# A change to a kernel

A Trainium2 kernel in raw Bass. Each change is traced through the code before it is run; then its result is given, and at the end why.

## The inputs

From the reference program:

~~~python
kernel_name = 'mk_gnn_resnorm_d2_gnn_r8_70e4b8'
~~~

The reference program's inputs, by name, type and shape:

~~~text
x: float32 [12500, 16]
src: int32 [400000]
dst: int32 [400000]
edge_type_8: int32 [400000]
L0_gnn_W1: float32 [8, 16, 16]
L0_gnn_root1: float32 [16, 16]
L0_gnn_b1: float32 [16]
L0_gnn_W2: float32 [8, 16, 16]
L0_gnn_root2: float32 [16, 16]
L0_gnn_b2: float32 [16]
L1_gnn_W1: float32 [64, 32]
L1_gnn_b1: float32 [64]
L1_gnn_W2: float32 [16, 64]
L1_gnn_b2: float32 [16]
~~~

## The kernel

This version passes the check below. Parts that the changes do not touch are left out, as marked.

~~~python
import numpy as np
import concourse.bass as bass
from concourse import mybir
from contextlib import ExitStack
P = 128
N, D, R, E = 12500, 16, 8, 400000
TG = 25
GE = P * TG
NG = E // GE
UNITS = [(0, 13), (13, 25)]
UMAX = 13
W = 128
NB = -(-N // P)
NP = NB * P
NW = NP // W
NACC = NP + W
CB = 7
CN = CB * P
# ... lines 19 to 30 stand in the diff
PER_TABLE = [[len(range(k, b - a, NT)) for k in range(NT)] for a, b in UNITS]
T_GROUP = [sum(p[k] for p in PER_TABLE) for k in range(NT)]
GR = 500 // TG
ROWS = -(-NG // GR)
assert GE * NG == E and NC * CB == NB and NG % 2 == 1
class Chain:
    def __init__(self, eng, sem):
        self.eng, self.sem, self.n = eng, sem, 0
    def do(self, ins):
        ins.then_inc(self.sem, 1)
        self.n += 1
    def wait(self, but=0):
        if self.n > but:
            self.eng.wait_ge(self.sem, self.n - but)
    def restart(self):
        if self.n:
            self.wait()
            self.eng.sem_clear(self.sem)
            self.n = 0
def each_group(eng, body, last=NG):
    with eng.Fori(0, last // 2) as h:
        for b in range(2):
            body(h * 2 + b, b, h)
    if last % 2:
        body(last - 1, 0, last // 2)
def build(nc, x, src, dst, et, l0w1, l0r1, l0b1, l0w2, l0r2, l0b2, l1w1, l1b1, l1w2, l1b2, out):
# ... lines 57 to 61 left out
    with ctx:
        def sb(name, shape, dt=f32):
            return ctx.enter_context(nc.sbuf_tensor(name, shape, dt))
        def sem(name):
            return ctx.enter_context(nc.semaphore(name))
        def sems(tag, names, pairs=""):
            s = {n: sem(f"{tag}_{n}") for n in names.split()}
            s.update({n: [sem(f"{tag}_{n}{k}") for k in range(2)] for n in pairs.split()})
            return s
        def carver(t):
            at = [0]
            def carve(*shape, dt=f32):
                size = int(np.prod(shape))
                words = size if dt != bf16 else -(-size // 2)
                v = t[:, at[0]:at[0] + words]
                at[0] += words
                assert at[0] <= t.shape[1], (at, t.shape)
                if dt != f32:
                    v = v.bitcast(dt)[:, 0:size]
                if len(shape) == 1:
                    return v
                names = "abcd"[:len(shape)]
# ... lines 84 to 90 stand in the diff
        src_i, dst_i, typ_i = (edges[:, k * NG * TG:(k + 1) * NG * TG].bitcast(i32).rearrange("p (g j) -> p g j", j=TG)
                               for k in range(3))
        fields = edges[:, 0:2 * NG * TG].bitcast(bf16).rearrange("p (g j f) -> p g j f", j=TG, f=4)
        LO, BLK, DST, TYP = range(4)
        src_s = edges[:, 2 * NG * TG:3 * NG * TG].bitcast(i32).rearrange("p (g j) -> p g j", j=TG)
        agg = sb("agg", [P, NACC])
        big = sb("big", [P, NACC])
        cnt = big[0:R, :]
        work = sb("work", [P, 6620])
        ident = sb("ident", [P, P])
        iota_w = sb("iota_w", [P, P])
        iota_r = sb("iota_r", [P, R])
        before = sb("before", [P, P])
# ... lines 104 to 109 stand in the diff
        dump = sb("dump", [P, 1])
        first_i = sb("first_i", [1, NG], i32)
        first_f = sb("first_f", [1, NG])
        base_tab = sb("base_tab", [P, NG + NW])
# ... lines 114 to 119 stand in the diff
        x_node = sb("x_node", [P, NB, D])
        wide_node = sb("wide_node", [P, NBS, D])
        h_node = wide_node[:, 0:NB, :]
        deg = sb("deg", [P, NB])
# ... lines 124 to 126 left out
        xs_c = sb("xs_c", [P, CB, D])
        xT_c = sb("xT_c", [ROW, CN])
        red = sb("red", [P, 2])
        red_all = sb("red_all", [P, 2])
# ... lines 131 to 137 stand in the diff
        typ_hot = carve(UMAX, R)
        rel = carve(UMAX)
        lo_hot = carve(TG, P, dt=bf16)
        blk_hot = carve(TG, NB, dt=bf16)
        es = [carve(3, TG, dt=i32) for _ in range(2)]
        lo_i, hi_i, rk_i = (carve(TG, dt=i32) for _ in range(3))
        neg, within, rank = (carve(TG) for _ in range(3))
# ... lines 145 to 153 left out
        carve = carver(big)
# ... lines 155 to 160 left out
        g_hid = [carve(4 * P) for _ in range(2)]
        msum = [carve(UMAX, D) for _ in range(2)]
        idx_o = [carve(UMAX, dt=i32) for _ in range(2)]
        idx_s = [carve(UMAX, dt=i32) for _ in range(2)]
# ... lines 165 to 189 stand in the diff
        ps_E = [bank[3], bank[4]]
        ps_xT = [bank[5], bank[6]]
        ps_o = bank[7]
# ... lines 193 to 200 stand in the diff
            sem(n) for n in "s_red s_redall s_flag s_tick s_vch s_ach".split())
# ... lines 202 to 218 stand in the diff
            return ap.rearrange("(b p) d -> p b d", p=P)
        @block.sync
        def _(sp):
            loads = []
            def load(o, i):
                sp.dma_start(o, i, allow_slow_non_contiguous=True).then_inc(s_loaded, 16)
                loads.append(1)
            sp.dma_start(first_i[0:1, :], dst.rearrange("(o g e) -> o g e", o=1, e=GE)[:, :, 0],
                         allow_slow_non_contiguous=True).then_inc(s_first, 16)
# ... lines 228 to 231 left out
            for k, (w, r, b) in enumerate(((l0w1, l0r1, l0b1), (l0w2, l0r2, l0b2))):
                load(wrel[k][:, :], w.rearrange("r d f -> (r d) f"))
                load(root[k][0:D, :], r)
                load(root[k][D:ROW, :], b.rearrange("(o f) -> o f", o=1))
            w1T = l1w1.rearrange("h k -> k h")
# ... lines 237 to 248 stand in the diff
                    sp.dma_start(o, i.rearrange(groups, p=P, j=TG)).then_inc(s_orig[n], 16)
            sp.wait_ge(s_flag, 1)
            fast = sp.value_load(flag_i[0:1, 0:1], min_val=0, max_val=1)
            with sp.If(fast == 1):
# ... lines 253 to 259 left out
                sp.dma_start(block_table[:, 0:TG], row_i.rearrange("p (g j) -> p g j", j=TG)).then_inc(so["blk"], 16)
# ... lines 261 to 263 left out
            sp.dma_start(blocks(h_table), h_node).then_inc(s_htab, 16)
            sp.wait_ge(s_flag, 2)
            fast2 = sp.value_load(flag_i[0:1, 1:2], min_val=0, max_val=1)
            with sp.If(fast2 == 1):
                sp.sem_inc(s_tick, 1)
# ... lines 269 to 284 stand in the diff
                    sp.dma_start(tab[k].rearrange("p (b d) -> p b d", d=D), blocks(sums[k][0:NP, :])).then_inc(s_sums, 16)
            sp.wait_ge(s_out, 1)
            sp.dma_start(blocks(out[0:(NB - 1) * P, :]), x_node[:, 0:NB - 1, :]).then_inc(s_out, 16)
            sp.dma_start(out[(NB - 1) * P:N, :], x_node[0:N - (NB - 1) * P, NB - 1, :]).then_inc(s_out, 16)
            sp.wait_ge(s_out, 33)
        LOADED = 16 * NLOAD
        @block.gpsimd
        def _(pool):
# ... lines 293 to 308 left out
            def gather(to, table, at):
                return pool.indirect_dma_start(out=to, out_offset=None, in_=table,
                                               in_offset=bass.IndirectOffsetOnAxis(ap=at, axis=0))
            def rows_general(s, table):
                with pool.Fori(0, NG) as g:
                    for u, (a, b) in enumerate(UNITS):
                        pool.wait_ge(s["xfree"][u], g + 1)
                        pool.sem_inc(s_tick, 1)
                        nc.gpsimd.tensor_copy(idx[u][:, 0:b - a], src_i[:, g, a:b]).then_inc(s["idx"], 1)
                        pool.wait_ge(s["idx"], 2 * g + (u + 1))
# ... lines 319 to 325 stand in the diff
                    if indices is None:
                        pool.wait_ge(s["es"][b], 48 * h + 48)
                        pool.sem_inc(s_tick, 1)
                    at = es[b][:, 0, :] if indices is None else indices[:, g, :]
                    nc.gpsimd.tensor_copy(idx[b][:, :], at).then_inc(s["idx"], 1)
# ... lines 331 to 341 stand in the diff
                rows_general(gen[0], x)
            pool.wait_ge(s_flag, 2)
# ... lines 344 to 352 stand in the diff
                pool.wait_ge(s_xtab, 32)
                def gather_unit(u, g):
                    a, b = UNITS[u]
                    pool.wait_ge(gs["xfree"][u], g + 1)
                    pool.sem_inc(s_tick, 1)
                    nc.gpsimd.tensor_copy(idx_s[u], src_i[:, g, a:a + b - a] if b - a == UMAX else src_i[:, g, a - 1:b]
                                          ).then_inc(gs["idx"], 1)
                    nc.gpsimd.tensor_copy(idx_d[u], dst_i[:, g, a:b] if b - a == UMAX else dst_i[:, g, a - 1:b]
                                          ).then_inc(gs["idx"], 1)
                    pool.wait_ge(gs["idx"], 4 * g + (2 * u + 2))
# ... lines 363 to 370 stand in the diff
                    pool.sem_inc(s_tick, 1)
                    pool.wait_ge(gs["idxo"], 2 * g + (u + 1))
                    pool.sem_inc(s_tick, 1)
                    for j in range(b - a):
                        k = j % NT
                        if j >= NT:
                            done = (PER_TABLE[0][k] if u else 0) + j // NT
                            pool.wait_ge(s_table[k], 16 * T_GROUP[k] * g + 16 * done)
                            pool.sem_inc(s_tick, 1)
# ... lines 380 to 394 left out
                for u in range(2):
                    scatter_unit(u, NG - 1)
                    scattered(u, NG - 1)
                pool.sem_inc(s_end, 1)
        @block.vector
# ... lines 400 to 405 stand in the diff
            dve.sem_inc(s_zeroed, 1)
            dve.wait_ge(s_iota, 7)
            band = node_buf[0:R, 0:P]
            ch.do(V.tensor_scalar(before[:, :], ident[:, :], 0.0, None, ALU.is_lt))
# ... lines 410 to 414 left out
            ch.do(V.tensor_scalar(expand[:, :], expand[:, :], 0.0, None, ALU.is_ge))
            dve.wait_ge(s_first, 16)
            ch.do(V.tensor_copy(first_f[0:1, :], first_i[0:1, :]))
            ch.wait()
# ... lines 419 to 435 stand in the diff
            off = work[:, 0:part]
            def flag(k, greatest, extra=None):
# ... lines 438 to 458 left out
            def one_hot(o, values, n, width, grid):
                return V.tensor_tensor(o, values.unsqueeze(2).to_broadcast([P, n, width]),
                                       grid.unsqueeze(1).to_broadcast([P, n, width]), ALU.is_equal)
# ... lines 462 to 464 left out
            def drain(base, count, s_acc, rows, counts):
                dve.wait_ge(s_acc, count)
                acc = agg[0:rows, bass.ds(base, W)]
                ch.do(V.tensor_tensor(acc, acc, ps_acc[0:rows, 0:W], ALU.add))
                if counts:
                    acc = cnt[:, bass.ds(base, W)]
                    ch.do(V.tensor_tensor(acc, acc, ps_cnt[0:R, 0:W], ALU.add))
# ... lines 472 to 502 left out
            def relational_and_sort():
                def group(g, b, h):
                    half = h
# ... lines 506 to 522 left out
                    base = dve.value_load(first_i[0:1, bass.ds(g, 1)], min_val=0, max_val=N - 1)
# ... lines 524 to 565 left out
                dve.sem_inc(so["rows"], 1)
# ... lines 567 to 579 left out
            def relational_sorted():
                def group(g, b, h):
                    base = dve.value_load(first_i[0:1, bass.ds(g, 1)], min_val=0, max_val=N - 1)
# ... lines 583 to 592 left out
            def nodes(phase):
                with dve.Fori(0, NC) as i:
# ... lines 595 to 599 left out
                    half = CN // 2
                    for h in range(2):
                        last = V.tensor_tensor(agg_c[:, h * half:(h + 1) * half], agg[:, bass.ds(i * CN + h * half, half)],
# ... lines 603 to 617 left out
            def wide(s):
                return s[:, :].unsqueeze(2).to_broadcast(full)
# ... lines 620 to 658 left out
            def reflections(n, v, xu, mu, t1, t2, t3, small, q):
# ... lines 660 to 708 left out
            def sheaf_unit(u, a, n, g, done):
# ... lines 710 to 731 left out
                v, xu, mu = g_vv[:, 0:n], g_xw[:, 0:n], g_msg[u][:, 0:n]
                xs = xx[u][:, 0:n, :].rearrange("p n (s r) -> p n s r", s=2)
                V.tensor_tensor(v.rearrange("p n s d -> p n (s d)"),
                                ps_v[:, 0:n * 2 * D].rearrange("p (n d) -> p n d", d=2 * D),
                                b_out[:, :].unsqueeze(1).to_broadcast([P, n, 2 * D]), ALU.add).then_inc(gs["vfree"], 1)
                dve.wait_ge(gs["gat"][u], g * (32 * n) + 32 * n)
                V.tensor_tensor(xu, xs[:, :, :, 0:D], xs[:, :, :, D:ROW].to_broadcast([P, n, 2, D]),
                                ALU.mult).then_inc(gs["xfree"][u], 1)
                dve.wait_ge(gs["xfree"][u], g + 2)
                reflections(n, v, xu, mu, g_m1[:, 0:n], g_m2[:, 0:n], g_m3[:, 0:n], g_small, g_qv[:, 0:n])
                ch.wait()
# ... lines 743 to 797 stand in the diff
            with dve.If(fast == 1):
                relational_and_sort()
# ... lines 800 to 805 left out
            dve.sem_inc(s_nodes, 1)
# ... lines 807 to 839 left out
        def _(act):
            A = nc.scalar
            ch = Chain(act, s_ach)
            def one_hot(o, negated, done):
                for j in range(TG):
                    ch.do(A.activation(o[:, j, :], iota_w[:, :], ACT.Square, bias=negated[:, j:j + 1]))
                ch.wait()
                A.activation(o, o, ACT.Relu, bias=1.0, scale=-1.0).then_inc(done, 1)
# ... lines 848 to 870 left out
            for phase in range(2):
                node = (x_node, wide_node)[phase]
# ... lines 873 to 875 left out
                with act.Fori(0, NC) as i:
# ... lines 877 to 881 left out
                    A.copy(xT_c[0:D, 4 * P:CN], ps_xT[1][0:D, 0:CN - 4 * P]).then_inc(s_xTc, 1)
            tmp = agg[:, 0:NB * D].rearrange("p (b d) -> p b d", d=D)
            act.wait_ge(s_exp, 1)
            A.activation(tmp, h_node, ACT.Exp).then_inc(s_act, 1)
            A.activation(deg[:, :], deg[:, :], ACT.Sqrt).then_inc(s_act, 1)
            act.wait_ge(s_exp, 2)
            A.activation(stat[1][:, :], stat[1][:, :], ACT.Ln).then_inc(s_act, 1)
            act.wait_ge(s_exp, 3)
            A.activation(stat[1][:, :], stat[1][:, :], ACT.Sqrt).then_inc(s_act, 1)
# ... lines 891 to 929 stand in the diff
                    for u, (a, b) in enumerate(UNITS):
                        nch = len(CHUNKS[u])
                        for s in range(nch + 1):
                            if s < nch:
                                m = (CHUNKS[u][s][1] - CHUNKS[u][s][0]) * P
                                act.wait_ge(gs["tr"], NCH * g + (done + s + 1))
                                A.copy(g_xT[s % 2][0:2 * ROW, 0:m], ps_t[s % 2][0:2 * ROW, 0:m]).then_inc(gs["xt"], 1)
                            if s > 0:
# ... lines 938 to 942 left out
                                A.activation(g_hid[c % 2][:, 0:m], ps_h[c % 2][:, 0:m], ACT.Relu,
                                             bias=b_hid[:, 0:1]).then_inc(gs["hs"], 1)
# ... lines 945 to 953 left out
        def _(pe):
            mm = nc.tensor.matmul
            def wait(s, value):
                pe.wait_ge(s, value)
                pe.sem_inc(s_tick, 1)
# ... lines 959 to 1040 left out
            def hidden_layers(tiles, s, rows, xT, hid, at, n0, n_all, v_at, v_wait):
                nch = len(tiles)
                for k in range(nch + 2):
                    if k < nch:
                        ca, cb = tiles[k]
                        for j in range(ca, cb):
                            last = nc.tensor.transpose(ps_t[k % 2][0:2 * ROW, (j - ca) * P:(j - ca + 1) * P],
                                                       rows[:, j, :], ident[:, :])
                        last.then_inc(s[at], 1)
                    if 0 < k <= nch:
                        c = k - 1
                        m = (tiles[c][1] - tiles[c][0]) * P
                        wait(s["xt"], n_all + (n0 + c + 1))
                        mm(ps_h[c % 2][:, 0:m], w_hid[:, :], xT[c % 2][0:2 * ROW, 0:m],
                           start=True, stop=True).then_inc(s["hp"], 1)
                    if k > 1:
                        c = k - 2
                        ca, cb = tiles[c]
                        wait(s["hs"], n_all + (n0 + c + 1))
                        if c == 0:
                            wait(s["vfree"], v_wait)
                        for j in range(ca, cb):
                            last = mm(v_at(j), hid[c % 2][:, (j - ca) * P:(j - ca + 1) * P], w_out[:, :], start=True, stop=True)
                        last.then_inc(s["vd"], 1)
            def sheaf_general():
                with pe.Fori(0, NG) as g:
                    done = 0
                    for u, (a, b) in enumerate(UNITS):
# ... lines 1069 to 1079 left out
                        wait(gs["msg"], 2 * g + (u + 1))
# ... lines 1081 to 1084 left out
                        with pe.Fori(0, NW) as w:
                            wait(gs["hot"], g * (2 * NW) + w + (u * NW + 1))
                            for j in range(n):
                                last = mm(ps_acc[0:D, 0:W], g_msg[u][:, j, 1, :], dst_hot[:, j, :], start=j == 0, stop=j == n - 1)
# ... lines 1089 to 1136 stand in the diff
            with pe.Else():
                relational_general(0)
            wait(s_nodes, 1)
# ... lines 1140 to 1173 left out
~~~

## The check

Each version is built for the chip and then run in the instruction-level simulator with its race detector on. The run must end, and the outputs must be finite and agree with the reference within bounds. A version can fail by a data race, a semaphore race, a deadlock, NaN or inf, wrong values, a read of memory that it has not written, or a refusal by the build. The simulator fills memory that was never written with NaN and refuses most reads of bytes that still belong to an earlier tile. The race detector takes semaphore waits and drains, with what follows from them, as order. Queue order serves between TensorE's matmuls and transposes, except in the row-tile case below; on another engine it does not order a compute instruction's write after an earlier compute instruction's read, whatever the distance. It also counts as data races, when nothing orders them, two engines on one PSUM bank and 32-partition quadrant, reads included; two matmuls from different row tiles of one tiling mode into one bank and quadrant; and two Pool instructions in which different Q7 cores both read or both write the same 16 partitions, the cores being counted from each operand's start partition. A wait on an engine's compute instruction covers its earlier compute instructions. Most reads of SBUF or PSUM bytes last written under another tensor's name are refused, padding included.

## Change 1, to the kernel above

~~~diff
--- before.py
+++ after.py
@@ -19,12 +19,17 @@
 NC = NB // CB
 HID = 64
 ROW = D + 1
+XS = 2 * D
+XY = XS + D
+XROW = XY + 3 * D // 2
 NT = 5
 TROWS = NP + P
 CHUNKS = [[(0, 4), (4, 8), (8, 12), (12, 13)], [(0, 4), (4, 8), (8, 12)]]
 NCH = sum(len(c) for c in CHUNKS)
 SPAN = 7
 NBS = NB + SPAN - 1
+HALVES = [0, 4, 7, 11, 14, 18, 21, TG]
+SUMMED = list(zip(HALVES, HALVES[1:]))
 QUADS = [(j, min(j + 4, TG)) for j in range(0, TG, 4)]
 NQ = len(QUADS)
 VSPLIT = 16
@@ -84,7 +89,9 @@
                 return v.rearrange(f"p ({' '.join(names)}) -> p {' '.join(names)}", **dict(zip(names, shape)))
             return carve
         h_table = nc.dram_tensor("h_table", [NP, D], f32).ap()
-        x1_table = nc.dram_tensor("x1_table", [TROWS, ROW], f32).ap()
+        x1_table = nc.dram_tensor("x1_table", [NP, XY], f32).ap()
+        win_table = nc.dram_tensor("win_table", [TROWS, XROW], f32).ap()
+        x1_plain = nc.dram_tensor("x1_plain", [NP, ROW], f32).ap()
         sums = [nc.dram_tensor(f"sums{k}", [TROWS, D], f32).ap() for k in range(NT)]
         block_table = nc.dram_tensor("block_table", [NG, 32], i32).ap()
         edges = sb("edges", [P, 3 * NG * TG])
@@ -104,6 +111,7 @@
         after = sb("after", [P, P])
         after_b = sb("after_b", [P, P], bf16)
         ones_b = sb("ones_b", [P, P], bf16)
+        ident_b = sb("ident_b", [P, P], bf16)
         earlier = sb("earlier", [P, TG, TG])
         expand = sb("expand", [R, P])
         ones = sb("ones", [P, P])
@@ -114,6 +122,8 @@
         wrel = [sb(f"wrel{k}", [P, D]) for k in range(2)]
         root = [sb(f"root{k}", [ROW, D]) for k in range(2)]
         w_hid = sb("w_hid", [2 * ROW, 2 * HID])
+        w_split = [sb(f"w_split{k}", [P, 2 * HID], bf16) for k in range(2)]
+        part_of = sb("part_of", [P, 4])
         b_hid = sb("b_hid", [2 * HID, 1])
         w_out = sb("w_out", [2 * HID, 2 * D])
         b_out = sb("b_out", [P, 2 * D])
@@ -131,7 +141,8 @@
         flag_f = sb("flag_f", [1, 2])
         flag_i = sb("flag_i", [1, 2], i32)
         idx = [sb(f"idx{b}", [P, TG], i32) for b in range(2)]
-        xx = [sb(f"xx{b}", [P, TG, 2 * ROW]) for b in range(2)]
+        xx_both = sb("xx_both", [P, 2 * TG * 2 * ROW])
+        xx = [xx_both[:, b * TG * 2 * ROW:(b + 1) * TG * 2 * ROW].rearrange("p (j r) -> p j r", r=2 * ROW) for b in range(2)]
         carve = carver(work)
         typ_x = carve(UMAX, R, D)
         dst_hot = carve(UMAX, W)
@@ -165,25 +176,35 @@
         idx_d = [carve(UMAX, dt=i32) for _ in range(2)]
         same, same_b = (carve(UMAX, P) for _ in range(2))
         tab = [big[:, k * NB * D:(k + 1) * NB * D] for k in range(NT)]
+        node_rows = big[:, 0:NB * XROW].rearrange("p (b f) -> p b f", f=XROW)
+        rest = big[:, NB * XROW:NB * (XROW + D)].rearrange("p (b d) -> p b d", d=D)
         carve = carver(big)
-        hot = [carve(TG, W) for _ in range(2)]
+        hot = [carve(TG, W, dt=bf16) for _ in range(2)]
         src_hot = carve(TG, P)
         msg_blk = carve(TG, SPAN, D)
         f_m1, f_m2 = (msg_blk.rearrange("p j s d -> p (j s d)")[:, k * TG * 2 * D:(k + 1) * TG * 2 * D].rearrange(
             "p (j s d) -> p j s d", s=2, d=D) for k in range(2))
+        w_four = big[:, 0:2 * HID]
+        w_rest = big[:, 2 * HID:4 * HID]
+        w_part = [big[:, (4 + k) * HID:(5 + k) * HID].bitcast(bf16) for k in range(3)]
         carve = carver(work)
-        f_vv, f_xw = (carve(TG, 2, D) for _ in range(2))
-        f_dT, f_xT, f_hid = ([carve(4 * P) for _ in range(2)] for _ in range(3))
+        f_vv = carve(TG, 2, D)
+        f_dT, f_xT = ([carve(4 * P, dt=bf16) for _ in range(2)] for _ in range(2))
+        f_hid = [carve(4 * P) for _ in range(2)]
         acc_odd = carve(NBS, D)
-        acc_src = [wide_node, acc_odd]
+        rows = [xx_both[:, 0:TG * (XY + D)].rearrange("p (j f) -> p j f", f=XY + D), carve(TG, XY + D)]
+        acc_w = carve(D)
+        msg_rest = carve(TG, D)
+        acc_src = [wide_node[:, :, :], acc_odd]
         carve = carver(node_buf)
         f_msg = carve(TG, 2, D)
         f_m3 = carve(TG, D)
         f_small = [carve(TG, 2) for _ in range(6)]
         f_qv = carve(TG)
         blk7 = [carve(TG, SPAN) for _ in range(2)]
-        f_neg = [carve(TG) for _ in range(2)]
-        xwin = [carve(ROW) for _ in range(2)]
+        f_neg = carve(TG)
+        xwin = [carve(XROW) for _ in range(2)]
+        msg_part = carve(TG, 3, D, dt=bf16)
         bank = [ctx.enter_context(nc.psum_tensor(f"bank{k}", [P, 512], f32)) for k in range(8)]
         ps_acc, ps_cnt, ps_hist = bank[0], bank[1], bank[2]
         ps_rank, ps_tot, ps_fld = bank[3], bank[4], bank[5]
@@ -193,8 +214,9 @@
         ps_t = [bank[1], bank[2]]
         ps_h = [bank[3], bank[4]]
         ps_v, ps_r, ps_s = bank[5], bank[6], bank[7]
-        ps_vv = [bank[5], bank[6]]
-        ps_x = bank[7]
+        ps_dT, ps_rT, ps_hid, ps_vv, ps_y = bank[1], bank[2], bank[3], [bank[4], bank[5]], bank[6]
+        ps_accw, ps_accT = bank[0][:, 0:D], bank[0][0:D, D:D + W]
+        ps_sum = [bank[7], bank[0][:, D + W:D + W + 3 * SPAN * D]]
         s_iota, s_consts, s_zeroed, s_loaded, s_dst, s_first, s_row = (
             sem(n) for n in "s_iota s_consts s_zeroed s_loaded s_dst s_first s_row".split())
         s_red, s_redall, s_flag, s_tick, s_vch, s_ach = (
@@ -202,17 +224,17 @@
         s_orig = [sem(f"s_orig{k}") for k in range(2)]
         s_inv, s_E, s_aggc, s_xsc, s_xTp, s_xTc, s_node, s_hnode = (
             sem(n) for n in "s_inv s_E s_aggc s_xsc s_xTp s_xTc s_node s_hnode".split())
-        s_nodes, s_htab, s_ztab, s_xtab, s_exp, s_act, s_end, s_free, s_sums, s_out = (
-            sem(n) for n in "s_nodes s_htab s_ztab s_xtab s_exp s_act s_end s_free s_sums s_out".split())
+        s_nodes, s_htab, s_ztab, s_rows, s_xtab, s_exp, s_act, s_end, s_free, s_sums, s_out = (
+            sem(n) for n in "s_nodes s_htab s_ztab s_rows s_xtab s_exp s_act s_end s_free s_sums s_out".split())
         gen = [sems(f"gen{k}", "idx hot acc hhot hist", "xfree gat") for k in range(2)]
         so = sems("sort", "idx part hot acc nlo lohot hist blkhot tot totc base nrl rlhot fld fldps fldc rows rowsps blk",
                   "es esfree xfree gat")
         fa = sems("rel2", "idx part hot acc", "xfree gat")
         gs = sems("sheafg", "idx hot acc tr xt hp hs vd vfree rr rused same msg sp ms idxo", "xfree gat scat")
         s_table = [sem(f"s_table{k}") for k in range(NT)]
-        sh = sems("sheaf", "idx hot acc tr dt xd xdc ttr xt hp hs vd vfree neg srchot msg msgblk sc drained",
+        sh = sems("sheaf", "idx hot tr dt xd xdc ttr xt hp hs vd vfree neg srchot msg msgblk acc accc accT sc drained",
                   "xfree gat win winfree")
-        NLOAD = 24
+        NLOAD = 40
         block = ctx.enter_context(nc.Block())
         groups = "(g p j) -> p g j"
         def blocks(ap):
@@ -237,12 +259,16 @@
             for half, (a, b) in enumerate(((0, ROW), (ROW, 0))):
                 load(w_hid[a:a + D, half * HID:(half + 1) * HID], w1T[0:D, :])
                 load(w_hid[b:b + D, half * HID:(half + 1) * HID], w1T[D:2 * D, :])
+                for k in range(4):
+                    for end, i in enumerate((half, 1 - half)):
+                        load(w_four[end * 4 * D + k * D:end * 4 * D + (k + 1) * D, half * HID:(half + 1) * HID],
+                             w1T[i * D:(i + 1) * D, :])
                 load(b_hid[half * HID:(half + 1) * HID, :], l1b1.rearrange("(h o) -> h o", o=1))
                 load(w_out[half * HID:(half + 1) * HID, half * D:(half + 1) * D], l1w2.rearrange("d h -> h d"))
                 load(b_out[:, half * D:(half + 1) * D], l1b2.partition_broadcast(P))
             for k in range(NT):
                 load(sums[k].rearrange("(p f) d -> p (f d)", p=P), agg[:, 0:TROWS * D // P])
-            load(x1_table[NP:TROWS, :], agg[:, 0:ROW])
+            load(win_table[NP:TROWS, :], agg[:, 0:XROW])
             assert len(loads) == NLOAD, len(loads)
             def load_edges(n):
                 for k, (o, i) in enumerate(((src_i, src), (dst_i, dst), (typ_i, et))):
@@ -269,16 +295,19 @@
             with sp.Else():
                 load_edges(1)
             sp.wait_ge(s_ztab, 1)
-            sp.dma_start(blocks(x1_table[0:NP, :])[:, :, 0:D], x_node[:, :, :]).then_inc(s_xtab, 16)
-            sp.dma_start(blocks(x1_table[0:NP, :])[:, :, D], deg[:, :], allow_slow_non_contiguous=True).then_inc(s_xtab, 16)
             with sp.If(fast2 == 1):
+                sp.wait_ge(s_rows, 1)
+                sp.dma_start(blocks(x1_table), node_rows[:, :, 0:XY]).then_inc(s_xtab, 16)
+                sp.dma_start(blocks(win_table[0:NP, :]), node_rows).then_inc(s_xtab, 16)
                 sp.wait_ge(s_xtab, 32)
                 def window(g, b, h):
                     sp.wait_ge(sh["winfree"][b], h + 1)
                     base = sp.value_load(first_i[0:1, bass.ds(g, 1)], min_val=0, max_val=N - 1)
-                    sp.dma_start(xwin[b], x1_table[bass.ds(base, W), :]).then_inc(sh["win"][b], 16)
+                    sp.dma_start(xwin[b], win_table[bass.ds(base, W), :]).then_inc(sh["win"][b], 16)
                 each_group(sp, window)
             with sp.Else():
+                sp.dma_start(blocks(x1_plain)[:, :, 0:D], x_node[:, :, :]).then_inc(s_xtab, 16)
+                sp.dma_start(blocks(x1_plain)[:, :, D], deg[:, :], allow_slow_non_contiguous=True).then_inc(s_xtab, 16)
                 sp.wait_ge(s_end, 1)
                 sp.wait_ge(s_free, 1)
                 for k in range(NT):
@@ -319,7 +348,7 @@
                         pool.sem_inc(s_tick, 1)
                         for j in range(b - a):
                             gather(xx[u][:, j, 0:D], table, idx[u][:, j:j + 1]).then_inc(s["gat"][u], 16)
-            def rows_by_group(s, table, cols, indices):
+            def rows_by_group(s, table, cols, indices, to):
                 def group(g, b, h):
                     pool.wait_ge(s["xfree"][b], h + 1)
                     pool.sem_inc(s_tick, 1)
@@ -331,11 +360,11 @@
                     pool.wait_ge(s["idx"], g + 1)
                     pool.sem_inc(s_tick, 1)
                     for j in range(TG):
-                        gather(xx[b][:, j, 0:cols], table, idx[b][:, j:j + 1]).then_inc(s["gat"][b], 16)
+                        gather(to[b][:, j, 0:cols], table, idx[b][:, j:j + 1]).then_inc(s["gat"][b], 16)
                 each_group(pool, group)
             fast = pool.value_load(flag_i[0:1, 0:1], min_val=0, max_val=1)
             with pool.If(fast == 1):
-                rows_by_group(so, x, D, None)
+                rows_by_group(so, x, D, None, xx)
                 worst(2)
             with pool.Else():
                 pool.wait_ge(s_orig[0], 48)
@@ -344,9 +373,9 @@
             pool.wait_ge(s_htab, 16)
             fast2 = pool.value_load(flag_i[0:1, 1:2], min_val=0, max_val=1)
             with pool.If(fast2 == 1):
-                rows_by_group(fa, h_table, D, src_s)
+                rows_by_group(fa, h_table, D, src_s, xx)
                 pool.wait_ge(s_xtab, 32)
-                rows_by_group(sh, x1_table, ROW, src_s)
+                rows_by_group(sh, x1_table, XY, src_s, rows)
             with pool.Else():
                 pool.wait_ge(s_orig[1], 48)
                 rows_general(gen[1], h_table)
@@ -363,8 +392,8 @@
                     pool.sem_inc(s_tick, 1)
                     o = UMAX - (b - a)
                     for j in range(b - a):
-                        gather(xx[u][:, j, 0:ROW], x1_table, idx_s[u][:, o + j:o + j + 1]).then_inc(gs["gat"][u], 16)
-                        gather(xx[u][:, j, ROW:2 * ROW], x1_table, idx_d[u][:, o + j:o + j + 1]).then_inc(gs["gat"][u], 16)
+                        gather(xx[u][:, j, 0:ROW], x1_plain, idx_s[u][:, o + j:o + j + 1]).then_inc(gs["gat"][u], 16)
+                        gather(xx[u][:, j, ROW:2 * ROW], x1_plain, idx_d[u][:, o + j:o + j + 1]).then_inc(gs["gat"][u], 16)
                 def scatter_unit(u, g):
                     a, b = UNITS[u]
                     pool.wait_ge(gs["ms"], 2 * g + (u + 2))
@@ -400,6 +429,14 @@
         def _(dve):
             V = nc.vector
             ch = Chain(dve, s_vch)
+            def in_parts(v, parts, rest):
+                ch.do(V.tensor_copy(parts[0], v))
+                ch.wait()
+                ch.do(V.tensor_tensor(rest, v, parts[0], ALU.subtract))
+                ch.wait()
+                ch.do(V.tensor_copy(parts[1], rest))
+                ch.wait()
+                ch.do(V.tensor_tensor(parts[2], rest, parts[1], ALU.subtract))
             for t in (agg, big, x_node, w_hid, w_out, xT_c, ones, ones_b, deg):
                 ch.do(V.memset(t[:], 1.0 if t in (ones, ones_b, xT_c) else 0.0))
             ch.wait()
@@ -419,17 +456,41 @@
             ch.do(V.tensor_tensor(expand[:, :], expand[:, :], band, ALU.mult))
             ch.do(V.tensor_scalar(ident[:, :], ident[:, :], 0.0, None, ALU.is_equal))
             ch.wait()
+            ch.do(V.tensor_copy(ident_b[:, :], ident[:, :]))
+            ch.wait()
             for s in (gen[0], gen[1], so, fa, gs, sh):
                 for t in s["xfree"]:
                     dve.sem_inc(t, 1)
             for s in (s_node, gs["vd"], gs["vfree"], gs["rused"], gs["ms"], *gs["scat"], *so["esfree"],
-                      *sh["winfree"], sh["vd"], sh["vfree"], sh["sc"]):
+                      *sh["winfree"], sh["vfree"], sh["xdc"]):
                 dve.sem_inc(s, 1)
+            dve.sem_inc(sh["drained"], NQ)
             dve.sem_inc(s_consts, 1)
             dve.wait_ge(s_row, 1)
             ch.do(V.tensor_copy(base_tab[:, 0:NG], ps_acc[:, 0:NG]))
             dve.wait_ge(s_dst, 16)
             dve.wait_ge(s_loaded, LOADED)
+            in_parts(w_four, w_part, w_rest)
+            place, is_w3 = part_of[:, 0:1], part_of[:, 1:2]
+            ch.do(V.tensor_scalar(place, dump[:, 0:1], -float(NP), None, ALU.add))
+            ch.wait()
+            ch.do(V.tensor_scalar(part_of[:, 1:2], place, 3.0 * D, None, ALU.is_ge))
+            ch.do(V.tensor_scalar(part_of[:, 2:3], place, 4.0 * D, None, ALU.is_lt))
+            ch.do(V.tensor_scalar(part_of[:, 3:4], place, 7.0 * D, None, ALU.is_ge))
+            ch.wait()
+            ch.do(V.tensor_tensor(is_w3, is_w3, part_of[:, 2:3], ALU.mult))
+            ch.wait()
+            ch.do(V.tensor_tensor(is_w3, is_w3, part_of[:, 3:4], ALU.add))
+            ch.wait()
+            ch.do(V.tensor_scalar(part_of[:, 2:3], is_w3, -1.0, 1.0, ALU.mult, ALU.add))
+            ch.do(V.tensor_scalar(w_four, w_part[2], is_w3, None, ALU.mult))
+            ch.wait()
+            ch.do(V.tensor_scalar(w_rest, w_part[0], part_of[:, 2:3], None, ALU.mult))
+            ch.do(V.tensor_scalar(w_split[1][:, :], w_part[1], part_of[:, 2:3], None, ALU.mult))
+            ch.wait()
+            ch.do(V.tensor_tensor(w_split[0][:, :], w_rest, w_four, ALU.add))
+            ch.wait()
+            ch.do(V.memset(big[:, 0:8 * HID], 0.0))
             ch.wait()
             PART = 5
             part = NG // PART * TG
@@ -743,55 +804,76 @@
                 dve.sem_inc(gs["msg"], 1)
                 all_windows(u, g, gs, D, False)
             def sheaf_sorted():
+                parts = node_rows.bitcast(bf16)
+                scaled = node_rows[:, :, XS:XY]
+                ch.do(V.tensor_tensor(scaled, y, wide(deg), ALU.mult))
+                in_parts(y, [parts[:, :, k * D:(k + 1) * D] for k in range(3)], rest)
+                ch.wait()
+                ch.do(V.tensor_copy(parts[:, :, 3 * D:4 * D], parts[:, :, 0:D]))
+                in_parts(scaled, [parts[:, :, 2 * XY + k * D:2 * XY + (k + 1) * D] for k in range(3)], rest)
+                ch.wait()
+                dve.sem_inc(s_rows, 1)
                 ch.do(V.memset(wide_node[:, :, :], 0.0))
                 ch.do(V.memset(acc_odd, 0.0))
-                ch.wait()
-                def front(g, b, h):
-                    ch.do(V.tensor_scalar(f_neg[b], fields[:, g, :, LO], -1.0, None, ALU.mult))
+                ch.do(V.tensor_scalar(f_neg, fields[:, 0, :, LO], -1.0, None, ALU.mult))
+                ch.wait()
+                dve.sem_inc(sh["neg"], 1)
+                dve.wait_ge(s_xtab, 32)
+                def front(g, b):
                     ch.do(one_hot(blk7[b], fields[:, g, :, BLK], TG, SPAN, iota_w[:, 0:SPAN]))
                     one_hot(hot[b], fields[:, g, :, DST], TG, W, iota_w[:, :]).then_inc(sh["hot"], 1)
-                def back(g, b, h):
-                    _, regs = nc.values_load_multi_w_load_instructions(
-                        block_table[bass.ds(g, 1), 0:TG], engines=[mybir.EngineType.DVE], min_val=0, max_val=NB - 1,
-                        skip_runtime_bounds_check_because="a node's number shifted right by 7 is below NB")
-                    base = dve.value_load(first_i[0:1, bass.ds(g, 1)], min_val=0, max_val=N - 1)
-                    dve.wait_ge(sh["vd"], NQ * g + (NQ + 1))
+                def back(g, b, h, ahead=2):
+                    dve.wait_ge(sh["vd"], NQ * g + NQ)
                     v2 = f_vv.rearrange("p n s d -> p n (s d)")
                     for k, (a, c) in enumerate(((0, VSPLIT), (VSPLIT, TG))):
                         n = c - a
                         ch.do(V.tensor_tensor(v2[:, a:c, :], ps_vv[k][:, 0:n * 2 * D].rearrange("p (n d) -> p n d", d=2 * D),
                                               b_out[:, :].unsqueeze(1).to_broadcast([P, n, 2 * D]), ALU.add))
-                    xs = xx[b][:, :, :].rearrange("p n (s r) -> p n s r", s=2)
-                    ch.do(V.tensor_tensor(f_xw, xs[:, :, :, 0:D], xs[:, :, :, D:ROW].to_broadcast([P, TG, 2, D]), ALU.mult))
                     ch.wait()
                     dve.sem_inc(sh["vfree"], 1)
+                    dve.wait_ge(sh["xdc"], g + 2)
+                    xu = rows[b][:, :, XS:XY + D].rearrange("p n (s d) -> p n s d", s=2)
+                    reflections(TG, f_vv, xu, f_msg, f_m1, f_m2, f_m3, f_small, f_qv)
+                    ch.wait()
                     dve.sem_inc(sh["xfree"][b], 1)
-                    reflections(TG, f_vv, f_xw, f_msg, f_m1, f_m2, f_m3, f_small, f_qv)
+                    in_parts(f_msg[:, :, 1, :], [msg_part[:, :, k, :] for k in range(3)], msg_rest)
                     ch.wait()
                     dve.sem_inc(sh["msg"], 1)
                     V.tensor_tensor(msg_blk, blk7[b].unsqueeze(3).to_broadcast([P, TG, SPAN, D]),
                                     f_msg[:, :, 0, :].unsqueeze(2).to_broadcast([P, TG, SPAN, D]),
                                     ALU.mult).then_inc(sh["msgblk"], 1)
-                    drain(base, g + 1, sh["acc"], D, False)
-                    for q, (a, c) in enumerate(QUADS):
-                        dve.wait_ge(sh["sc"], NQ * g + (q + 2))
+                    if ahead == 2:
+                        dve.wait_ge(sh["acc"], g + 1)
+                        dve.sem_inc(s_tick, 1)
+                        dve.wait_ge(sh["msgblk"], g + 1)
+                        dve.sem_inc(s_tick, 1)
+                        front(g + 2, b)
+                    _, regs = nc.values_load_multi_w_load_instructions(
+                        block_table[bass.ds(g, 1), 0:TG], engines=[mybir.EngineType.DVE], min_val=0, max_val=NB - 1,
+                        skip_runtime_bounds_check_because="a node's number shifted right by 7 is below NB")
+                    base = dve.value_load(first_i[0:1, bass.ds(g, 1)], min_val=0, max_val=N - 1)
+                    dve.wait_ge(sh["accT"], g + 1)
+                    acc = agg[0:D, bass.ds(base, W)]
+                    ch.do(V.tensor_tensor(acc, acc, ps_accT, ALU.add))
+                    for q, (a, c) in enumerate(SUMMED):
+                        dve.wait_ge(sh["sc"], NQ * g + (q + 1))
                         for j in range(a, c):
-                            acc = acc_src[j % 2].rearrange("p b d -> p (b d)") if j % 2 else \
-                                wide_node[:, :, :].rearrange("p b d -> p (b d)")
-                            acc = acc[:, bass.ds(regs[j] * D, SPAN * D)]
+                            acc = acc_src[j % 2].rearrange("p b d -> p (b d)")[:, bass.ds(regs[j] * D, SPAN * D)]
                             ch.wait(1)
-                            last = V.tensor_tensor(acc, acc, ps_h[q % 2][:, (j - a) * SPAN * D:(j - a + 1) * SPAN * D], ALU.add)
-                            ch.do(last)
+                            ch.do(V.tensor_tensor(acc, acc, ps_sum[q % 2][:, (j - a) * SPAN * D:(j - a + 1) * SPAN * D], ALU.add))
                         ch.wait()
                         dve.sem_inc(sh["drained"], 1)
+                    if ahead:
+                        ch.do(V.tensor_scalar(f_neg, fields[:, g + 1, :, LO], -1.0, None, ALU.mult))
+                        ch.wait()
+                        dve.sem_inc(sh["neg"], 1)
                     ch.restart()
-                front(0, 0, 0)
+                front(0, 0)
+                front(1, 1)
                 ch.restart()
-                def turn(g, b, h):
-                    front(g + 1, 1 - b, h + b)
-                    back(g, b, h)
-                each_group(dve, turn, NG - 1)
-                back(NG - 1, 0, NG // 2)
+                each_group(dve, back, NG - 2)
+                back(NG - 2, 1, NG // 2 - 1, ahead=1)
+                back(NG - 1, 0, NG // 2, ahead=0)
                 ch.do(V.tensor_tensor(wide_node[:, :, :], wide_node[:, :, :], acc_odd, ALU.add))
                 ch.restart()
             fast = dve.value_load(flag_i[0:1, 0:1], min_val=0, max_val=1)
@@ -891,39 +973,48 @@
             act.wait_ge(s_ztab, 1)
             fast2 = act.value_load(flag_i[0:1, 1:2], min_val=0, max_val=1)
             with act.If(fast2 == 1):
-                def front(g, b, h):
-                    for q, (a, c) in enumerate(QUADS):
-                        m = (c - a) * P
-                        act.wait_ge(sh["tr"], NQ * g + (q + 1))
-                        A.copy(f_dT[q % 2][:, 0:m], ps_t[q % 2][:, 0:m]).then_inc(sh["dt"], 1)
-                    act.wait_ge(sh["xd"], g + 1)
-                    A.copy(xx[b][:, :, ROW:2 * ROW], ps_x[:, 0:TG * ROW].rearrange("p (n r) -> p n r", r=ROW)).then_inc(sh["xdc"], 1)
-                    for s in range(NQ + 1):
-                        if s < NQ:
-                            m = (QUADS[s][1] - QUADS[s][0]) * P
-                            act.wait_ge(sh["ttr"], NQ * g + (s + 1))
-                            A.copy(f_xT[s % 2][0:2 * ROW, 0:m], ps_t[s % 2][0:2 * ROW, 0:m]).then_inc(sh["xt"], 1)
-                        if s > 0:
-                            c = s - 1
-                            m = (QUADS[c][1] - QUADS[c][0]) * P
-                            act.wait_ge(sh["hp"], NQ * g + (c + 1))
+                def squares(a, c):
+                    for j in range(a, c):
+                        ch.do(A.activation(src_hot[:, j, :], iota_w[:, :], ACT.Square, bias=f_neg[:, j:j + 1]))
+                def reduce(g):
+                    ch.wait()
+                    A.activation(src_hot, src_hot, ACT.Relu, bias=1.0, scale=-1.0).then_inc(sh["srchot"], 1)
+                    act.wait_ge(sh["acc"], g + 1)
+                    A.copy(acc_w, ps_accw).then_inc(sh["accc"], 1)
+                    ch.restart()
+                def rounds(g, b, before=None):
+                    if before is not None:
+                        act.wait_ge(sh["neg"], before + 1)
+                        act.sem_inc(s_tick, 1)
+                    for k in range(NQ + 2):
+                        if k < NQ:
+                            m = (QUADS[k][1] - QUADS[k][0]) * P
+                            act.wait_ge(sh["tr"], NQ * g + (k + 1))
+                            A.copy(f_dT[k % 2][:, 0:m], ps_dT[:, 0:m]).then_inc(sh["dt"], 1)
+                        if 0 < k <= NQ:
+                            m = (QUADS[k - 1][1] - QUADS[k - 1][0]) * P
+                            act.wait_ge(sh["ttr"], NQ * g + k)
+                            A.copy(f_xT[(k - 1) % 2][:, 0:m], ps_rT[:, 0:m]).then_inc(sh["xt"], 1)
+                        if k > 1:
+                            m = (QUADS[k - 2][1] - QUADS[k - 2][0]) * P
+                            act.wait_ge(sh["hp"], NQ * g + (k - 1))
                             act.sem_inc(s_tick, 1)
-                            act.wait_ge(sh["vd"], NQ * g + (max(c - 1, 0) + 1))
-                            A.activation(f_hid[c % 2][:, 0:m], ps_h[c % 2][:, 0:m], ACT.Relu,
-                                         bias=b_hid[:, 0:1]).then_inc(sh["hs"], 1)
-                def back(g, b, h):
-                    act.wait_ge(sh["hot"], g + 1)
-                    act.sem_inc(s_tick, 1)
-                    act.wait_ge(sh["sc"], NQ * g + 1)
-                    act.sem_inc(s_tick, 1)
-                    one_hot(src_hot, f_neg[b], sh["srchot"])
-                    ch.restart()
-                front(0, 0, 0)
+                            A.activation(f_hid[k % 2][:, 0:m], ps_hid[:, 0:m], ACT.Relu, bias=b_hid[:, 0:1]).then_inc(sh["hs"], 1)
+                        if k == NQ:
+                            act.wait_ge(sh["xd"], g + 1)
+                            A.copy(rows[b][:, :, XY:XY + D],
+                                   ps_y[:, 0:TG * D].rearrange("p (n d) -> p n d", d=D)).then_inc(sh["xdc"], 1)
+                        if before is not None and k < NQ:
+                            squares(*QUADS[k])
+                rounds(0, 0)
                 def turn(g, b, h):
-                    back(g, b, h)
-                    front(g + 1, 1 - b, h + b)
+                    rounds(g + 1, 1 - b, g)
+                    reduce(g)
                 each_group(act, turn, NG - 1)
-                back(NG - 1, 0, NG // 2)
+                act.wait_ge(sh["neg"], NG)
+                act.wait_ge(sh["sc"], NQ * (NG - 1))
+                squares(0, TG)
+                reduce(NG - 1)
             with act.Else():
                 with act.Fori(0, NG) as g:
                     done = 0
@@ -1089,48 +1180,84 @@
                             last.then_inc(gs["acc"], 1)
                         done += len(CHUNKS[u])
             def sheaf_sorted():
-                def front(g, b, h):
-                    wait(sh["hot"], g + 1)
-                    wait(sh["win"][b], 16 * h + 16)
-                    for q in range(NQ + 1):
-                        if q < NQ:
-                            a, c = QUADS[q]
-                            for j in range(a, c):
-                                last = nc.tensor.transpose(ps_t[q % 2][:, (j - a) * P:(j - a + 1) * P], hot[b][:, j, :], ident[:, :])
-                            last.then_inc(sh["tr"], 1)
-                        if q:
-                            a, c = QUADS[q - 1]
-                            wait(sh["dt"], NQ * g + q)
-                            for j in range(a, c):
-                                last = mm(ps_x[:, j * ROW:(j + 1) * ROW], f_dT[(q - 1) % 2][:, (j - a) * P:(j - a + 1) * P],
-                                          xwin[b], start=True, stop=True)
-                    last.then_inc(sh["xd"], 1)
-                    wait(sh["gat"][b], 16 * TG * h + 16 * TG)
-                    wait(sh["xdc"], g + 1)
-                    pe.sem_inc(sh["winfree"][b], 1)
-                    hidden_layers(QUADS, sh, xx[b], f_xT, f_hid, "ttr", 0, NQ * g,
-                                  lambda j: ps_vv[j // VSPLIT][:, (j % VSPLIT) * 2 * D:(j % VSPLIT + 1) * 2 * D], g + 1)
-                def back(g, b, h):
+                def acc(g, b):
                     wait(sh["msg"], g + 1)
                     for j in range(TG):
-                        last = mm(ps_acc[0:D, 0:W], f_msg[:, j, 1, :], hot[b][:, j, :], start=j == 0, stop=j == TG - 1)
+                        for k in range(3):
+                            last = mm(ps_accw, hot[b][:, j, :], msg_part[:, j, k, :],
+                                      start=j == 0 and k == 0, stop=j == TG - 1 and k == 2)
                     last.then_inc(sh["acc"], 1)
+                def rounds(g, b, h, between=None):
+                    for k in range(NQ + 3):
+                        if k:
+                            if k <= NQ:
+                                wait(sh["dt"], NQ * g + k)
+                        else:
+                            wait(sh["hot"], g + 1)
+                        if k < NQ:
+                            a, c = QUADS[k]
+                            for j in range(a, c):
+                                last = mm(ps_dT[:, (j - a) * P:(j - a + 1) * P], hot[b][:, j, :], ident_b[:, :], start=True, stop=True)
+                            last.then_inc(sh["tr"], 1)
+                        if k > 1 and k <= NQ + 1:
+                            wait(sh["xt"], NQ * g + (k - 1))
+                        if 0 < k <= NQ:
+                            a, c = QUADS[k - 1]
+                            dT = f_dT[(k - 1) % 2]
+                            parts = xwin[b].bitcast(bf16)
+                            if k == 1:
+                                wait(sh["win"][b], 16 * h + 16)
+                                wait(sh["gat"][b], 16 * TG * h + 16 * TG)
+                                wait(sh["xdc"], g + 1)
+                            for j in range(a, c):
+                                for i in range(3):
+                                    last = mm(ps_y[:, j * D:(j + 1) * D], dT[:, (j - a) * P:(j - a + 1) * P],
+                                              parts[:, 2 * XY + i * D:2 * XY + (i + 1) * D], start=i == 0, stop=i == 2)
+                            if k == NQ:
+                                last.then_inc(sh["xd"], 1)
+                            for j in range(a, c):
+                                mm(ps_rT[0:4 * D, (j - a) * P:(j - a + 1) * P], rows[b][:, j, 0:XS].bitcast(bf16), ident_b[:, :],
+                                   start=True, stop=True)
+                            mm(ps_rT[4 * D:8 * D, 0:(c - a) * P], parts[:, 0:4 * D], dT[:, 0:(c - a) * P],
+                               start=True, stop=True).then_inc(sh["ttr"], 1)
+                        if k > 2:
+                            wait(sh["hs"], NQ * g + (k - 2))
+                        if 1 < k <= NQ + 1:
+                            m = (QUADS[k - 2][1] - QUADS[k - 2][0]) * P
+                            for i in range(2):
+                                last = mm(ps_hid[:, 0:m], w_split[i][:, :], f_xT[k % 2][:, 0:m], start=i == 0, stop=i == 1)
+                            last.then_inc(sh["hp"], 1)
+                        if k == NQ + 1:
+                            pe.sem_inc(sh["winfree"][b], 1)
+                        if k > 2:
+                            a, c = QUADS[k - 3]
+                            if k == 3:
+                                wait(sh["vfree"], g + 1)
+                            for j in range(a, c):
+                                o = ps_vv[j // VSPLIT][:, (j % VSPLIT) * 2 * D:(j % VSPLIT + 1) * 2 * D]
+                                last = mm(o, f_hid[(k - 3) % 2][:, (j - a) * P:(j - a + 1) * P], w_out[:, :], start=True, stop=True)
+                            last.then_inc(sh["vd"], 1)
+                        if k == NQ - 1 and between:
+                            between()
+                def back(g):
                     wait(sh["msgblk"], g + 1)
                     wait(sh["srchot"], g + 1)
-                    for q, (a, c) in enumerate(QUADS):
-                        if q > 1:
-                            wait(sh["drained"], NQ * g + (q - 1))
+                    for q, (a, c) in enumerate(SUMMED):
+                        wait(sh["drained"], NQ * g + (NQ + q - 1))
                         for j in range(a, c):
-                            last = mm(ps_h[q % 2][:, (j - a) * SPAN * D:(j - a + 1) * SPAN * D], src_hot[:, j, :],
+                            last = mm(ps_sum[q % 2][:, (j - a) * SPAN * D:(j - a + 1) * SPAN * D], src_hot[:, j, :],
                                       msg_blk[:, j, :, :].rearrange("p s d -> p (s d)"), start=True, stop=True)
                         last.then_inc(sh["sc"], 1)
-                    wait(sh["drained"], NQ * g + NQ)
-                front(0, 0, 0)
+                        if q == 1:
+                            wait(sh["accc"], g + 1)
+                            mm(ps_accT, acc_w, ident[:, :], start=True, stop=True).then_inc(sh["accT"], 1)
+                rounds(0, 0, 0)
                 def turn(g, b, h):
-                    front(g + 1, 1 - b, h + b)
-                    back(g, b, h)
+                    rounds(g + 1, 1 - b, h + b, lambda: acc(g, b))
+                    back(g)
                 each_group(pe, turn, NG - 1)
-                back(NG - 1, 0, NG // 2)
+                acc(NG - 1, 0)
+                back(NG - 1)
             fast = pe.value_load(flag_i[0:1, 0:1], min_val=0, max_val=1)
             with pe.If(fast == 1):
                 relational_and_sort()
~~~

### Trace

1. The diff, in order:
- Constants: XS=32, XY=48, XROW=72. HALVES and SUMMED give seven ranges of at most 4 columns.
- DRAM: `x1_table` is 48 wide; `win_table` and `x1_plain` are new.
- SBUF: `ident_b`, `w_split`, `part_of`, and `xx_both` under `xx`. `big`, `work` and `node_buf` are carved again (`node_rows`, `rest`, `hot` in bf16, `rows`, `acc_w`, `msg_rest`, `msg_part`, one `f_neg`).
- PSUM: `ps_dT` bank 1, `ps_rT` 2, `ps_hid` 3, `ps_vv` 4 and 5, `ps_y` 6. `ps_sum` is bank 7 and bank 0 columns 144:480. `ps_accw` is bank 0 columns 0:16, `ps_accT` bank 0 columns 16:144 on partitions 0:16.
- Semaphores: `s_rows`, `accc`, `accT`; starting values for `xdc` (1) and `drained` (7); none for `vd` and `sc`. NLOAD is 40.
- sync: 16 loads of `w_four`, the pad of `win_table`, table stores by branch. Pool: `rows_by_group` takes `to`.
- vector: `in_parts`, weight splitting, new `front` and `back`. scalar: `rounds`, `squares`, `reduce`. tensor: `acc`, `rounds`, `back`.

2. Is there space? `work`: 800 + 512 + 512 + 1024 + 1664 + 1600 + 16 + 400 = 6528, at most 6620. `rows[0]` takes 1600 of 2·25·34 = 1700. `big`: `node_rows` 7056 plus `rest` 1568 is 8624 of 12672; the two `hot`, `src_hot` and `msg_blk` take 3200 + 3200 + 2800 = 9200. `node_buf` needs 2644 words, and its declaration is left out, so that sum stays open. Bank 0 ends at column 480 of 512.

3. Are the loads counted right? The inner loops add 2·4·2 = 16, so 24 + 16 = 40, equal to NLOAD. `w_four` has rows 0 to 127, all covered. Vector reads it after `dve.wait_ge(s_loaded, LOADED)`. The split parts sit at columns 256:448, and the closing memset covers 0:512, after a `ch.wait()`.

4. Who writes the tables first? Vector fills `node_rows`, waits, and increments `s_rows`; sync stores after `sp.wait_ge(s_rows, 1)`. The `hot` buffers overlie `node_rows`, but `dve.wait_ge(s_xtab, 32)` stands before `front(0, 0)`. `src_hot` (columns 3200:6400) overlies it too, and scalar could see `neg` early. However its `rounds(0, 0)` waits on `tr`, which follows `hot`, which follows that wait. Ordered.

5. Are operands legal? Products pair bf16 with bf16 or fp32 with fp32. `ps_rT[4 * D:8 * D]` begins at partition 64 with 64 columns, a legal column tile, and both outputs contract over the same 128 rows. Each accumulation into `ps_y` or `ps_hid` closes before another `start` in that bank. `ps_accw` accumulates 75 matmuls without another group between them.

6. Follow the tensor pipeline for g=0. At k=1, `dt` >= 1 frees bank 1 for the second tile. At k=2, `xt` >= 1 frees bank 2. At k=3, `hs` >= 1 frees `ps_hid` for tile 1. The last trips reach `xt` = 7 at k=8 and `hs` = 7 at k=9, so the next group starts on released banks. `ps_y` for g=1 waits `xdc` >= 2, which is the start value 1 plus scalar's copy for g=0. Those banks hold.

7. Can the engines block each other? Tensor's `rounds(1)` waits `vfree` >= 2 at k=3, given by vector's `back(0)` after `vd` >= 7. `acc(0)` at k=6 waits `msg` >= 1, from the same `back(0)`. Scalar's `rounds(1, 1, 0)` waits `neg` >= 1, given before the loop. Vector then waits `accT` >= 1, which comes from tensor `back(0)` after scalar's `reduce(0)`. At the end, `each_group` to 123 calls `front` up to g=124, and `ahead=1` and `ahead=0` stop there. No cycle appears.

8. Are buffers reused safely? `hot[b]` is rewritten by `front(g + 2, b)` after `acc` >= g+1, which covers tensor's earlier reads. `blk7[b]` waits on `msgblk`. `f_neg` is rewritten after vector waited all seven `sc` of the group, and these follow `srchot`, after scalar's squares. `rows[b]` is released by `xfree` after the reflections, and tensor's reads precede the `vd` that vector waited on.

9. Bank 0 now serves three engines. Does vector's read of `ps_accT` meet a tensor write? After `accT`, tensor fills bank 7 at q=2 and bank 0 at q=3. The q=3 write waits `drained` >= 7g+9, two releases of this group, both after vector's `ps_accT` add. Vector's read of `ps_sum[1]` follows its `accT` wait, so the write of `ps_accT` is finished. That pair is ordered.

10. Does scalar's read of `ps_accw` meet a tensor write? Scalar's `reduce(g)` issues the Relu with `.then_inc(sh["srchot"], 1)`, then `act.wait_ge(sh["acc"], g + 1)`, then `A.copy(acc_w, ps_accw).then_inc(sh["accc"], 1)`. Tensor's `back(g)` waits `msgblk` and `srchot` >= g+1. For g=0, q=0 waits `drained` >= 6 and writes bank 7. q=1 waits `drained` >= 7, already met by the starting 7, and writes `ps_sum[1]`, bank 0, on all 128 partitions. Only after those matmuls stands `if q == 1: wait(sh["accc"], g + 1)`.

11. Could another chain carry the copy? `srchot` comes from the Relu, ahead of the copy, so it does not cover it. The value 7g+7 of `drained` is supplied by the previous groups' drains, which precede this copy. `msgblk` comes from vector, which has not waited on `accc`. Tensor's last `rounds` waits on `hs` and `xt`, from scalar work before `reduce(g)`. Nothing orders the copy before the q=1 matmuls. The reverse has no order either: the copy waits on `acc` alone. The columns differ (0:16 against 144:480), but bank and quadrants are the same. The Trainium skill's PSUM page states that different addresses in one bank and quadrant still collide, and that the guard must be by bank and quadrant, not by address. This holds for every g, the final `reduce(NG - 1)` included, g=124 waiting `drained` >= 875.

12. Do the values hold otherwise? The three-part sums rebuild fp32 closely, and the weight pieces w1, w2, w3 pair with the stacked parts. No NaN source shows: the pad rows of `win_table` are loaded from the zeroed `agg`.

13. Weighing: the only fault found is the unordered pair in bank 0, scalar's copy of `ps_accw` against tensor's q=1 writes of `ps_sum[1]`, on the sorted path from the first group. The undisclosed size of `node_buf` is a lesser risk of a build refusal. The forecast is a data race by the PSUM bank rule.

Verdict before the run: it fails with a data race (chance of passing: 10 in 100).

### Result

The version failed with a data race.

~~~text
PsumBankConflict: PSUM bank conflict (core 0): PE WRITE(bank0) and the earlier Activation READ(bank0) both use PSUM bank 0, partitions 0-31, and nothing orders them: the earlier instruction is Activation instruction #6909 and engine PE is only synchronized with Activation instructions through #6908.
Prior Instruction I-5808 : ACT TensorCopy wait:S[sheaf_acc]>=R[Activation_tmp_5707] out=[dt.float32@work_set+6112:[[6620, 128], [1, 16]]] in=[dt.float32@bank0_set:[[512, 128], [1, 16]]]  update:S[sheaf_accc]++1
Current Instruction I-7493 :  PE Matmult out=[dt.float32@bank0_set+144:[[512, 128], [1, 112]]] in=[dt.float32@big_set+6848:[[12672, 128], [1, 112]], dt.float32@big_set+3712:[[12672, 128], [1, 128]]] start_tensor_calc=True stop_tensor_calc=True tile_size=(128, 128) tile_position=(0, 0) 
~~~

## Trying a fix

Steps 10 and 11 found this fault. ACT I-5808 is `A.copy(acc_w, ps_accw)`, 16 columns of `bank0`; PE I-7493 is the first q=1 matmul, 112 columns from +144 in `bank0`. PE is synchronized only through #6908, while the copy is #6909. The `accc` wait must precede these matmuls.

~~~diff
--- before.py
+++ after.py
@@ -1245,4 +1245,6 @@
                     for q, (a, c) in enumerate(SUMMED):
                         wait(sh["drained"], NQ * g + (NQ + q - 1))
+                        if q == 1:
+                            wait(sh["accc"], g + 1)
                         for j in range(a, c):
                             last = mm(ps_sum[q % 2][:, (j - a) * SPAN * D:(j - a + 1) * SPAN * D], src_hot[:, j, :],
@@ -1250,5 +1252,4 @@
                         last.then_inc(sh["sc"], 1)
                         if q == 1:
-                            wait(sh["accc"], g + 1)
                             mm(ps_accT, acc_w, ident[:, :], start=True, stop=True).then_inc(sh["accT"], 1)
                 rounds(0, 0, 0)
~~~

The copy now ends before any q=1 write of bank 0, and the later `ps_accT` matmul inherits the order. No cycle appears: scalar's copy needs only `acc` >= g+1, which tensor issues before `back(g)`. Vector's bank 0 reads follow `accT`, hence the copy. Counts and space stay the same. The remaining risk is a later fault or a value error hidden by this early stop. Chance of passing: 82 in 100.

The patched version passed the check.

The run confirms the cause: with the `accc` wait ahead of the q=1 matmuls, the check passes; no chip ran it. This is a cure. It gives up the overlap of those matmuls with the copy. Moving the `acc` wait and the copy ahead of the Relu in `reduce` would also serve. "needs only `acc` >= g+1" is false: `reduce(g)` also follows the waits in scalar's `rounds` and its `neg` wait, all met before `back(g)`.

## Why change 1 failed

The deciding rule, from the Trainium skill's PSUM page and the check text, is that two engines must be ordered per bank and quadrant, even on different columns. Before the change scalar read nothing of bank 0 in this phase: vector drained `ps_acc` there, and the odd sums went to `ps_h[1]`, bank 4. A chip is exposed too: by that page an overlap raises `PSUM_COLLISION` and can corrupt the read (not run).

The trace in hindsight. The forecast before the first run was right, for the right cause. Steps 10 and 11 decided it, and they hold. The recounts agree: the message's work_set+6112 confirms step 2's layout up to `acc_w`, and 2644 words for `node_buf` and 875 at g=124 also hold. The failing run got through the build, which settled step 2's doubt about the undisclosed size of `node_buf`. That failure left the value argument of step 12 open. The patched version keeps the splitting and met the bounds.

To carry over. When a second PSUM buffer shares a bank and a 32-partition quadrant with one that another engine still reads, check that the next write there waits, directly or through another engine, on that read's own increment or on a later one that covers it. An increment from an earlier instruction on the reading engine does not cover it, and disjoint columns do not help.
